# First full hand-synchronised kernel for the cross-attention plus channel-mix layer: five engine programs, a looped two-block round, split-precision scores

A Trainium2 kernel in raw Bass, reviewed for correctness before it was run.

## The reference

~~~python
import numpy as np
import jax
import jax.numpy as jnp
def _softmax(x, axis=-1):
    return jax.nn.softmax(x, axis=axis)
def _gelu(x):
    return jax.nn.gelu(x, approximate=True)
def _silu(x):
    return jax.nn.silu(x)
def _sigmoid(x):
    return jax.nn.sigmoid(x)
def _layernorm(x, axis=-1, eps=1e-05):
    m = jnp.mean(x, axis=axis, keepdims=True)
    v = jnp.var(x, axis=axis, keepdims=True)
    return (x - m) / jnp.sqrt(v + eps)
def _scatter_add(tgt, idx, src, axis=0):
    return tgt.at[idx].add(src)
def _segment_sum(src, seg, n):
    return jax.ops.segment_sum(src, seg, n)
kernel_name = 'mk_xattn_ffn_d1_seqx_r4_625a29'
def setup_inputs(seed: int=0):
    np.random.seed(seed)
    _w = jnp.asarray
    def _rec_inputs():
        import jax
        import jax.numpy as jnp
        _rk = jax.random.key(seed)
        x = -0.0002928 + 1 * jax.random.normal(jax.random.fold_in(_rk, 1), (4, 1024, 256), jnp.float32)
        _lenS = 1024 - jax.random.randint(jax.random.fold_in(_rk, 7), (4,), 0, max(1, 1024 // 4) + 1, jnp.int32)
        _lenS2 = 154 - jax.random.randint(jax.random.fold_in(_rk, 8), (4,), 0, max(1, 154 // 4) + 1, jnp.int32)
        _ctx_1024P = jax.random.normal(jax.random.fold_in(_rk, 11), (4, 16, 256), jnp.float32)
        _ctx_1024c = jax.random.dirichlet(jax.random.fold_in(_rk, 511), 0.3 * jnp.ones((16,), jnp.float32), (4, 154))
        _ctx_1024t = jnp.einsum('bsk,bkd->bsd', _ctx_1024c, _ctx_1024P)
        _ctx_1024t = _ctx_1024t * jax.lax.rsqrt(jnp.mean(jnp.square(_ctx_1024t)) + 1e-12) * 0.953939
        ctx_1024 = -1.39393e-06 + 0.999914 * (_ctx_1024t + 0.3 * jax.random.normal(jax.random.fold_in(_rk, 611), (4, 154, 256), jnp.float32))
        return (x, ctx_1024)
    x, ctx_1024 = _rec_inputs()
    def _L0_xattn_setup():
        import jax, jax.numpy as jnp
        import numpy as np
        NUM_HEADS = 16
        D_MODEL = 256
        HEAD_DIM = D_MODEL // NUM_HEADS
        SCALE = 8.0 / HEAD_DIM
        LN_EPS = 1e-05
        def _layernorm(x, g, b):
            mu = jnp.mean(x, axis=-1, keepdims=True)
            var = jnp.mean(jnp.square(x - mu), axis=-1, keepdims=True)
            return (x - mu) * jax.lax.rsqrt(var + LN_EPS) * g + b
        key = jax.random.key(seed)
        ks = jax.random.split(key, 8)
        B, N, M = (2, 512, 512)
        std = 1.0 / np.sqrt(D_MODEL)
        return {'x1': jax.random.normal(ks[0], (B, N, D_MODEL), jnp.float32), 'x2': jax.random.normal(ks[1], (B, M, D_MODEL), jnp.float32), 'Wq': jax.random.normal(ks[2], (D_MODEL, D_MODEL), jnp.float32) * std, 'Wk': jax.random.normal(ks[3], (D_MODEL, D_MODEL), jnp.float32) * std, 'Wv': jax.random.normal(ks[4], (D_MODEL, D_MODEL), jnp.float32) * std, 'Wp': jax.random.normal(ks[5], (D_MODEL, D_MODEL), jnp.float32) * std, 'bp': jnp.zeros((D_MODEL,), jnp.float32), 'ln_g': jnp.ones((HEAD_DIM,), jnp.float32), 'ln_b': jnp.zeros((HEAD_DIM,), jnp.float32)}
    _L0_xattn_all = _L0_xattn_setup()
    _L0_xattn_in = {k: v for k, v in _L0_xattn_all.items() if k in ('Wq', 'Wk', 'Wv', 'Wp', 'bp', 'ln_g', 'ln_b')}
    del _L0_xattn_all
    def _L0_ffn_setup():
        import jax, jax.numpy as jnp
        import numpy as np
        DIM = 256
        def _reference_tuple_inner(x, W_r, W_k, W_v, mu_r, mu_k):
            B, T, C = x.shape
            x_prev = jnp.concatenate([jnp.zeros((B, 1, C), x.dtype), x[:, :-1, :]], axis=1)
            xr = mu_r * x + (1.0 - mu_r) * x_prev
            xk = mu_k * x + (1.0 - mu_k) * x_prev
            r = jax.nn.sigmoid(jnp.einsum('btc,dc->btd', xr, W_r))
            k = jnp.einsum('btc,dc->btd', xk, W_k)
            k_act = jnp.square(jax.nn.relu(k))
            out = r * jnp.einsum('btc,dc->btd', k_act, W_v)
            new_state = x[:, -1, :]
            return (out, new_state)
        key = jax.random.key(seed)
        ks = jax.random.split(key, 6)
        B, T, C = (8, 512, DIM)
        x = jax.random.normal(ks[0], (B, T, C), dtype=jnp.float32)
        s = 1.0 / np.sqrt(C)
        W_r = jax.random.uniform(ks[1], (C, C), jnp.float32, -s, s)
        W_k = jax.random.uniform(ks[2], (C, C), jnp.float32, -s, s)
        W_v = jax.random.uniform(ks[3], (C, C), jnp.float32, -s, s)
        mu_r = jax.random.uniform(ks[4], (C,), jnp.float32)
        mu_k = jax.random.uniform(ks[5], (C,), jnp.float32)
        return {'x': x, 'W_r': W_r, 'W_k': W_k, 'W_v': W_v, 'mu_r': mu_r, 'mu_k': mu_k}
    _L0_ffn_all = _L0_ffn_setup()
    _L0_ffn_in = {k: v for k, v in _L0_ffn_all.items() if k in ('W_r', 'W_k', 'W_v', 'mu_r', 'mu_k')}
    del _L0_ffn_all
    return {'x': x, 'ctx_1024': ctx_1024, 'L0_xattn_Wq': _L0_xattn_in['Wq'], 'L0_xattn_Wk': _L0_xattn_in['Wk'], 'L0_xattn_Wv': _L0_xattn_in['Wv'], 'L0_xattn_Wp': _L0_xattn_in['Wp'], 'L0_xattn_bp': _L0_xattn_in['bp'], 'L0_xattn_ln_g': _L0_xattn_in['ln_g'], 'L0_xattn_ln_b': _L0_xattn_in['ln_b'], 'L0_ffn_W_r': _L0_ffn_in['W_r'], 'L0_ffn_W_k': _L0_ffn_in['W_k'], 'L0_ffn_W_v': _L0_ffn_in['W_v'], 'L0_ffn_mu_r': _L0_ffn_in['mu_r'], 'L0_ffn_mu_k': _L0_ffn_in['mu_k']}
def reference(x, ctx_1024, L0_xattn_Wq, L0_xattn_Wk, L0_xattn_Wv, L0_xattn_Wp, L0_xattn_bp, L0_xattn_ln_g, L0_xattn_ln_b, L0_ffn_W_r, L0_ffn_W_k, L0_ffn_W_v, L0_ffn_mu_r, L0_ffn_mu_k):
    import jax
    import jax.numpy as jnp
    def _L0_xattn_ref(x1, x2, Wq, Wk, Wv, Wp, bp, ln_g, ln_b):
        import jax, jax.numpy as jnp
        import numpy as np
        NUM_HEADS = 16
        D_MODEL = 256
        HEAD_DIM = D_MODEL // NUM_HEADS
        SCALE = 8.0 / HEAD_DIM
        LN_EPS = 1e-05
        def _layernorm(x, g, b):
            mu = jnp.mean(x, axis=-1, keepdims=True)
            var = jnp.mean(jnp.square(x - mu), axis=-1, keepdims=True)
            return (x - mu) * jax.lax.rsqrt(var + LN_EPS) * g + b
        B, N, C = x1.shape
        M = x2.shape[1]
        H, D = (NUM_HEADS, HEAD_DIM)
        q = (x1 @ Wq.T).reshape(B, N, H, D).transpose(0, 2, 1, 3)
        k = (x2 @ Wk.T).reshape(B, M, H, D).transpose(0, 2, 1, 3)
        v = (x2 @ Wv.T).reshape(B, M, H, D).transpose(0, 2, 1, 3)
        q = _layernorm(q, ln_g, ln_b)
        k = _layernorm(k, ln_g, ln_b)
        q = q * SCALE
        attn = jnp.einsum('bhnd,bhmd->bhnm', q, k)
        attn = jax.nn.softmax(attn, axis=-1)
        out = jnp.einsum('bhnm,bhmd->bhnd', attn, v)
        out = out.transpose(0, 2, 1, 3).reshape(B, N, C)
        return out @ Wp.T + bp
    def _L0_ffn_ref(x, W_r, W_k, W_v, mu_r, mu_k):
        import jax, jax.numpy as jnp
        import numpy as np
        DIM = 256
        def _reference_tuple_inner(x, W_r, W_k, W_v, mu_r, mu_k):
            B, T, C = x.shape
            x_prev = jnp.concatenate([jnp.zeros((B, 1, C), x.dtype), x[:, :-1, :]], axis=1)
            xr = mu_r * x + (1.0 - mu_r) * x_prev
            xk = mu_k * x + (1.0 - mu_k) * x_prev
            r = jax.nn.sigmoid(jnp.einsum('btc,dc->btd', xr, W_r))
            k = jnp.einsum('btc,dc->btd', xk, W_k)
            k_act = jnp.square(jax.nn.relu(k))
            out = r * jnp.einsum('btc,dc->btd', k_act, W_v)
            new_state = x[:, -1, :]
            return (out, new_state)
        return _reference_tuple_inner(x, W_r, W_k, W_v, mu_r, mu_k)[0]
    x = x + _L0_xattn_ref(_layernorm(x, axis=-1), ctx_1024, L0_xattn_Wq, L0_xattn_Wk, L0_xattn_Wv, L0_xattn_Wp, L0_xattn_bp, L0_xattn_ln_g, L0_xattn_ln_b)
    x = x + _L0_ffn_ref(_layernorm(x, axis=-1), L0_ffn_W_r, L0_ffn_W_k, L0_ffn_W_v, L0_ffn_mu_r, L0_ffn_mu_k)
    return x
_drawn_inputs = setup_inputs
def setup_inputs(seed=0):
    import zlib
    import numpy as np
    out = dict(_drawn_inputs(seed))
    spreads = {'L0_xattn_bp': (0.0, 0.1), 'L0_xattn_ln_g': (1.0, 0.2), 'L0_xattn_ln_b': (0.0, 0.324)}
    factors = {'L0_ffn_W_r': 3.42, 'L0_ffn_mu_r': 7.941}
    for name, (base, spread) in spreads.items():
        noise = np.random.default_rng([zlib.crc32(name.encode()), seed]).standard_normal(out[name].shape)
        drawn = base * np.exp(spread * noise) if base else spread * noise
        out[name] = jnp.asarray(drawn.astype(out[name].dtype))
    for name, factor in factors.items():
        out[name] = (out[name] * factor).astype(out[name].dtype)
    return out
~~~

## The kernel

A first version; none has passed the check yet.

The kernel computes the whole layer in eight blocks of 512 tokens. Attention for block t overlaps the query preparation of block t+1 and the output projection and FFN of block t-1. LayerNorm means are folded into centred K and Q weights. Scores run as float32r matmuls over stacked high, low, constant and maximum rows, so one product yields score minus maximum. Every hand-over is an explicit counting semaphore, and blocks 1 to 6 run in a three-trip `Fori`.

~~~python
from contextlib import ExitStack
import numpy as np
import concourse.bass as bass
from concourse import mybir
ALU = mybir.AluOpType
ACT = mybir.ActivationFunctionType
F32 = mybir.dt.float32
F32R = mybir.dt.float32r
I32 = mybir.dt.int32
AX_X = mybir.AxisListType.X
P = 128
B, N, C = 4, 1024, 256
M, H, D = 154, 16, 16
SCALE = 8.0 / D
EPS = 1e-5
T = 512
BLOCKS = B * N // T
J = T // P
KC = C // P
G = H // 2
GROUPS = H // 4
M0, M1 = P, M - P
SLOT = 32
KPAD = M + 6
ROW_HI, ROW_HI2, ROW_LO, ROW_ONE, ROW_MAX, ROWS = 0, 32, 64, 96, 98, 102
WK, WV, WQ, WP, FR, FK, FV = range(7)
NW = 7
AUX_MU_R, AUX_MU_K, AUX_G, AUX_B, AUX_BP, AUX_ID = 0, 2, 4, 20, 36, 36 + C
AUX = AUX_ID + P
def wait(eng, sem, value):
    if isinstance(value, int) and value <= 0:
        return
    eng.wait_ge(sem, value)
class Steps:
    def __init__(self, eng, sem, before):
        self.eng, self.sem, self.before, self.n = eng, sem, before, 0
    def then(self, ins):
        self.n += 1
        ins.then_inc(self.sem, 1)
        self.eng.wait_ge(self.sem, self.before + self.n)
def xattn_ffn(nc, x, context, weights, aux, out):
    x_rows = x.rearrange("(t j p) c -> t p j c", j=J, p=P)
    out_rows = out.rearrange("(t j p) c -> t p j c", j=J, p=P)
    with ExitStack() as stack:
        def sb(name, shape, dt=F32):
            return stack.enter_context(nc.sbuf_tensor(name, shape, dt))
        def ps(name, shape):
            return stack.enter_context(nc.psum_tensor(name, shape, F32))
        def sem(name):
            return stack.enter_context(nc.semaphore(name))
        w = sb("w", [P, KC, NW, C])
        aux_sb = sb("aux_sb", [P, AUX])
        ident = aux_sb[:, AUX_ID:AUX_ID + P]
        minus_half = sb("minus_half", [P, J])
        eps = sb("eps", [P, J])
        spare = sb("spare", [P, 2])
        gs = sb("gs", [P, 2, D])
        wsum = sb("wsum", [P, 2, KC, H])
        cx = sb("cx", [P, KC, 2 * P])
        kb = sb("kb", [P, 2, G, 2, KPAD], F32R)
        kr = sb("kr", [P, 2, G, P], F32R)
        vm = sb("vm", [P, 2, H, SLOT])
        vr = sb("vr", [P, 2, GROUPS, P])
        ks = sb("ks", [P, 2, G, 2, ROWS])
        kf = sb("kf", [P, 2, C])
        kt = sb("kt", [P, 2, C])
        kst = sb("kst", [P, 5, 2 * H])
        x_in = sb("x_in", [P, 2, J, C])
        st = sb("st", [P, 2, J, 6])
        mv = sb("mv", [P, 2, J, 2])
        ve = sb("ve", [P, 2, J])
        rs = sb("rs", [P, 2, J])
        xn = sb("xn", [P, J, C])
        x1t = sb("x1t", [P, KC, T])
        qn = sb("qn", [P, J, C])
        qst = sb("qst", [P, 5, J * H])
        qh = sb("qh", [P, KC, T])
        ql = sb("ql", [P, KC, T])
        xq = sb("xq", [P, 2, G, T], F32R)
        nmax = sb("nmax", [P, J, H])
        cs = sb("cs", [P, J, G, 4])
        ct = sb("ct", [4 * G, T])
        e = sb("e", [P, 10, T])
        osb = sb("osb", [P, 2, T])
        rl = sb("rl", [P, J, 4])
        on = sb("on", [P, J, C])
        ot = sb("ot", [P, KC, T])
        xb = sb("xb", [P, 2, J, C])
        x2 = sb("x2", [P, J, C])
        x2t = sb("x2t", [P, 2, KC, T + 1])
        xd = sb("xd", [P, KC, T])
        xr = sb("xr", [P, KC, T])
        xk = sb("xk", [P, KC, T])
        rt = sb("rt", [P, J, C])
        ps_a = ps("ps_a", [P, 3, T])
        ps_b = ps("ps_b", [P, 2, T])
        ps_o = ps("ps_o", [P, T])
        ps_w = ps("ps_w", [P, 2, T])
        def sems(text):
            return [sem(name) for name in text.split()]
        aux_in, w_in, w_rest_in, cx_in, zeroed, centred, w_steps = sems("aux_in w_in w_rest_in cx_in zeroed centred w_steps")
        x_in_landed, stacked, max_placed = (sems(f"{n}0 {n}1") for n in ("x_landed", "stacked", "max_placed"))
        k_steps, ks_ready, keys_odd = sems("k_steps ks_ready keys_odd")
        mv1_ready, rs1_ready, xn1_ready, x1t_ready, x1t_copied = sems("mv1_ready rs1_ready xn1_ready x1t_ready x1t_copied")
        q_ready, q_squared, q_steps, qn_ready = sems("q_ready q_squared q_steps qn_ready")
        qt_ready, qh_ready, ql_ready = sems("qt_ready qh_ready ql_ready")
        b_ready, b_read = sems("b_ready b_read")
        c_steps, cs_ready, ct_ready, ct_copied = sems("c_steps cs_ready ct_ready ct_copied")
        a_ready, e_ready, o_ready, o_copied, on_t_ready, o_steps, on_ready = sems(
            "a_ready e_ready o_ready o_copied on_t_ready o_steps on_ready")
        ot_ready, ot_copied, y_ready, xb_ready, x2_ready = sems("ot_ready ot_copied y_ready xb_ready x2_ready")
        mv2_ready, rs2_ready, xn2_ready, x2t_ready, x2t_copied = sems("mv2_ready rs2_ready xn2_ready x2t_ready x2t_copied")
        ln1_steps, ln2_steps, p_steps, xd_ready, xr_ready, xk_ready = sems(
            "ln1_steps ln2_steps p_steps xd_ready xr_ready xk_ready")
        ln_steps = (ln1_steps, ln2_steps)
        k2_ready, relu_ready, kact_ready = sems("k2_ready relu_ready kact_ready")
        r_ready, gate_ready, kv2_ready, gated, out_ready, stored, carried = sems(
            "r_ready gate_ready kv2_ready gated out_ready stored carried")
        ZEROED = 13
        KEY_BANKS, MAX_BANKS = 8, J * G
        def banks_before_max(t, b):
            return MAX_BANKS * t + KEY_BANKS * (b + 1)
        def blocks_attended(b, par):
            return b + 1 if par == 0 else b
        block = stack.enter_context(nc.Block())
        def rounds(eng, one_round):
            one_round(0, 0, 0, False, True)
            with eng.Fori(0, (BLOCKS - 2) // 2) as i:
                one_round(2 * i + 1, i + 1, 1, True, True)
                one_round(2 * i + 2, i + 1, 0, True, True)
            one_round(BLOCKS - 1, B, 1, True, False)
        @block.sync
        def _(sp):
            def load_x(t, par):
                wait(sp, xb_ready, t - 1)
                wait(sp, xn1_ready, t - 1)
                sp.dma_start(x_in[:, par], x_rows[t]).then_inc(x_in_landed[par], 16)
            def load_context(b):
                if not (isinstance(b, int) and b == 0):
                    wait(sp, b_ready, banks_before_max(2 * b - 2, b - 1) - KEY_BANKS + 2)
                sp.dma_start(cx[:, :, 0:M], context[b]).then_inc(cx_in, 16)
            def copy_keys(b):
                wait(sp, b_read, banks_before_max(2 * b, b))
                wait(sp, o_ready, GROUPS * 2 * b)
                sp.dma_start(kb[0:ROWS, 1].bitcast(F32), kb[0:ROWS, 0].bitcast(F32)).then_inc(keys_odd, 16)
                sp.dma_start(kr[0:ROWS, 1].bitcast(F32), kr[0:ROWS, 0].bitcast(F32)).then_inc(keys_odd, 16)
                sp.dma_start(vm[:, 1], vm[:, 0]).then_inc(keys_odd, 16)
                sp.dma_start(vr[:, 1], vr[:, 0]).then_inc(keys_odd, 16)
            def stack_queries(t, par):
                wait(sp, a_ready, 5 * GROUPS * (t - 1))
                wait(sp, qh_ready, KC * (t + 1))
                for row, src in ((ROW_HI, qh), (ROW_HI2, qh), (ROW_LO, ql)):
                    if src is ql:
                        wait(sp, ql_ready, KC * (t + 1))
                    for r in range(4):
                        sp.dma_start(xq[row:row + 32, par, r:G:4, :].bitcast(F32),
                                     src[32 * r:32 * r + 32, :, :]).then_inc(stacked[par], 16)
            def place_maxima(t, par):
                wait(sp, ct_copied, t + 1)
                for g in range(G):
                    sp.dma_start(xq[ROW_MAX:ROWS, par, g, :].bitcast(F32),
                                 ct[4 * g:4 * g + 4, :]).then_inc(max_placed[par], 16)
            def store(t):
                wait(sp, out_ready, 2 * (t + 1))
                sp.dma_start(out_rows[t], rt[:, :, :]).then_inc(stored, 16)
            def one_round(t, b, par, finish, prepare):
                if prepare:
                    if par == 1:
                        load_context(b)
                    load_x(t + 1, 1 - par)
                if par == 0:
                    copy_keys(b)
                if prepare:
                    stack_queries(t + 1, 1 - par)
                    place_maxima(t + 1, 1 - par)
                if finish:
                    store(t - 1)
            sp.dma_start(aux_sb[:, :], aux).then_inc(aux_in, 16)
            sp.dma_start(w[:, :, 0:3, :], weights[:, :, 0:3, :]).then_inc(w_in, 16)
            load_x(0, 0)
            sp.wait_ge(zeroed, 1)
            load_context(0)
            sp.dma_start(w[:, :, 3:NW, :], weights[:, :, 3:NW, :]).then_inc(w_rest_in, 16)
            stack_queries(0, 0)
            place_maxima(0, 0)
            rounds(sp, one_round)
            store(BLOCKS - 1)
            sp.wait_ge(stored, 16 * BLOCKS)
        @block.tensor
        def _(pe):
            reader = [None, None]
            def free(hf):
                if reader[hf]:
                    wait(pe, *reader[hf])
            def transpose_tiles(src, hf, done):
                for j in range(J):
                    last = pe.transpose(ps_w[:, hf, P * j:P * j + P], src[:, j, P * hf:P * hf + P], ident)
                last.then_inc(done, 1)
            def project_rows(src, weight, hf, done):
                for j in (2 * hf, 2 * hf + 1):
                    for kc in range(KC):
                        last = pe.matmul(ps_w[:, hf, C * (j % 2):C * (j % 2) + C], src[:, kc, P * j:P * j + P],
                                         w[:, kc, weight, :], start=(kc == 0), stop=(kc == KC - 1))
                last.then_inc(done, 1)
            def x1_transposed(t):
                pe.wait_ge(xn1_ready, t + 1)
                for hf in range(2):
                    free(hf)
                    transpose_tiles(xn, hf, x1t_ready)
                    reader[hf] = (x1t_copied, 2 * t + hf + 1)
            def queries(t):
                pe.wait_ge(x1t_copied, 2 * (t + 1))
                for hf in range(2):
                    free(hf)
                    project_rows(x1t, WQ, hf, q_ready)
                    reader[hf] = (qn_ready, 2 * t + hf + 1)
            def q_transposed(t):
                pe.wait_ge(qn_ready, 2 * (t + 1))
                for hf in range(2):
                    free(hf)
                    transpose_tiles(qn, hf, qt_ready)
                    reader[hf] = (ql_ready, 2 * t + hf + 1)
            def keys(b):
                pe.wait_ge(cx_in, 16 * (b + 1))
                u = banks_before_max(2 * b, b) - KEY_BANKS
                for ch in range(2):
                    wait(pe, b_read, u + ch - 1)
                    for kc in range(KC):
                        last = pe.matmul(ps_b[:, ch, :], cx[:, kc, P * ch:P * ch + P],
                                         w[:, kc, WK:WV + 1, :].rearrange("p a b -> p (a b)"),
                                         start=(kc == 0), stop=(kc == KC - 1))
                    last.then_inc(b_ready, 1)
            def keys_transposed(b):
                u = banks_before_max(2 * b, b) - KEY_BANKS
                pe.wait_ge(ks_ready, b + 1)
                for n in range(2, 6):
                    wait(pe, b_read, u + n - 1)
                    for h in range(4):
                        last = pe.transpose(ps_b[0:ROWS, n % 2, P * h:P * h + P],
                                            ks[:, 0, 2 * (n - 2) + h // 2, h % 2, :], ident)
                    last.then_inc(b_ready, 1)
                for n in range(6, 8):
                    wait(pe, b_read, u + n - 1)
                    for h in range(8):
                        last = pe.matmul(ps_b[0:ROWS, n % 2, SLOT * h:SLOT * h + M1],
                                         ks[0:M1, 1, 4 * (n - 6) + h // 2, h % 2, :],
                                         aux_sb[0:M1, AUX_ID:AUX_ID + M1], start=True, stop=True)
                    last.then_inc(b_ready, 1)
            def score_tile(t, b, par, j):
                u = banks_before_max(t, b) + G * j
                if j == 0:
                    pe.wait_ge(b_read, u)
                    pe.wait_ge(stacked[par], 16 * 12 * (b + 1))
                    if par == 1:
                        pe.wait_ge(keys_odd, 64 * (b + 1))
                for g in range(G):
                    pe.wait_ge(b_read, u + g - 1)
                    pe.matmul(ps_b[:, g % 2, 0:2 * M].rearrange("p (a m) -> p a m", a=2),
                              xq[0:ROW_MAX, par, g, P * j:P * j + P], kb[0:ROW_MAX, par, g, :, 0:M],
                              start=True, stop=True).then_inc(b_ready, 1)
            def maxima_transposed(t):
                pe.wait_ge(cs_ready, t + 1)
                free(0)
                for j in range(J):
                    last = pe.transpose(ps_w[0:4 * G, 0, P * j:P * j + P],
                                        cs[:, j].rearrange("p g q -> p (g q)"), ident)
                last.then_inc(ct_ready, 1)
                reader[0] = (ct_copied, t + 1)
            def attend_unit(t, b, par, n):
                gr, k = n // 5, n % 5
                if n == 0:
                    pe.wait_ge(max_placed[par], 128 * blocks_attended(b, par))
                wait(pe, e_ready, 20 * t + ((-1, 0, -2)[n] if n < 3 else n - 2))
                if k < 4:
                    h = 4 * gr + k
                    last = pe.matmul(ps_a[:, n % 3, :], kb[0:ROWS, par, h // 2, h % 2, 0:M0],
                                     xq[0:ROWS, par, h // 2, :], start=True, stop=True)
                else:
                    for g in (2 * gr, 2 * gr + 1):
                        last = pe.matmul(ps_a[:, n % 3, :], kr[0:ROWS, par, g, :], xq[0:ROWS, par, g, :],
                                         start=(g == 2 * gr), stop=(g == 2 * gr + 1))
                last.then_inc(a_ready, 1)
            def weigh_values(t, par, gr):
                pe.wait_ge(e_ready, 20 * t + 5 * gr + 5)
                wait(pe, on_ready, 4 * t + gr)
                pe.matmul(ps_o[:, :], vr[:, par, gr, :], e[:, (5 * gr + 4) % 10, :], start=True, stop=False,
                          skip_group_check=True)
                for k in range(4):
                    last = pe.matmul(ps_o[SLOT * k:SLOT * k + SLOT, :], vm[:, par, 4 * gr + k, :],
                                     e[:, (5 * gr + k) % 10, :], start=False, stop=True,
                                     skip_group_check=True)
                last.then_inc(o_ready, 1)
            def values_transposed(t, gr):
                pe.wait_ge(o_copied, 4 * t + gr + 1)
                for j in range(J):
                    last = pe.transpose(ps_o[:, P * j:P * j + P], osb[:, gr % 2, P * j:P * j + P], ident)
                last.then_inc(on_t_ready, 1)
            def o_transposed(t):
                pe.wait_ge(on_ready, 4 * (t + 1))
                for hf in range(2):
                    free(hf)
                    transpose_tiles(on, hf, ot_ready)
                    reader[hf] = (ot_copied, 2 * t + hf + 1)
            def out_projection(t):
                pe.wait_ge(ot_copied, 2 * (t + 1))
                for hf in range(2):
                    free(hf)
                    project_rows(ot, WP, hf, y_ready)
                    reader[hf] = (x2_ready, 2 * t + hf + 1)
            def x2_transposed(t):
                pe.wait_ge(xn2_ready, t + 1)
                for hf in range(2):
                    free(hf)
                    transpose_tiles(xn, hf, x2t_ready)
                    reader[hf] = (x2t_copied, 2 * t + hf + 1)
            def ffn_keys(t):
                pe.wait_ge(xk_ready, 2 * (t + 1))
                for hf in range(2):
                    free(hf)
                    for kc in range(KC):
                        last = pe.matmul(ps_w[:, hf, :], w[:, kc, FK, P * hf:P * hf + P], xk[:, kc, :],
                                         start=(kc == 0), stop=(kc == KC - 1))
                    last.then_inc(k2_ready, 1)
                    reader[hf] = (kact_ready, 2 * t + hf + 1)
            def ffn_gate(t):
                pe.wait_ge(xr_ready, 2 * (t + 1))
                for hf in range(2):
                    free(hf)
                    project_rows(xr, FR, hf, r_ready)
                    reader[hf] = (gate_ready, 2 * t + hf + 1)
            def ffn_values(t):
                pe.wait_ge(kact_ready, 2 * (t + 1))
                for hf in range(2):
                    free(hf)
                    project_rows(xd, FV, hf, kv2_ready)
                    reader[hf] = (gated, 2 * t + hf + 1)
            def one_round(t, b, par, finish, prepare):
                def attend(first, last):
                    for n in range(first, last + 1):
                        attend_unit(t, b, par, n)
                reader[0], reader[1] = (ct_copied, t + 1), (gated, 2 * t - 2)
                if finish:
                    o_transposed(t - 1)
                attend(0, 2)
                if finish:
                    out_projection(t - 1)
                if prepare:
                    x1_transposed(t + 1)
                attend(3, 4)
                if prepare:
                    queries(t + 1)
                    if par == 1:
                        keys(b)
                attend(5, 7)
                weigh_values(t, par, 0)
                attend(8, 9)
                values_transposed(t, 0)
                if finish:
                    x2_transposed(t - 1)
                if prepare:
                    q_transposed(t + 1)
                weigh_values(t, par, 1)
                attend(10, 12)
                if prepare and par == 1:
                    keys_transposed(b)
                values_transposed(t, 1)
                if finish:
                    ffn_keys(t - 1)
                attend(13, 14)
                if prepare:
                    score_tile(t + 1, b, 1 - par, 0)
                    score_tile(t + 1, b, 1 - par, 1)
                weigh_values(t, par, 2)
                if finish:
                    ffn_gate(t - 1)
                attend(15, 17)
                values_transposed(t, 2)
                if prepare:
                    score_tile(t + 1, b, 1 - par, 2)
                    score_tile(t + 1, b, 1 - par, 3)
                attend(18, 19)
                if finish:
                    ffn_values(t - 1)
                if prepare:
                    maxima_transposed(t + 1)
                weigh_values(t, par, 3)
                values_transposed(t, 3)
            pe.wait_ge(aux_in, 16)
            pe.wait_ge(centred, 1)
            keys(0)
            x1_transposed(0)
            queries(0)
            q_transposed(0)
            keys_transposed(0)
            for j in range(J):
                score_tile(0, 0, 0, j)
            maxima_transposed(0)
            pe.wait_ge(w_rest_in, 16)
            rounds(pe, one_round)
            last = BLOCKS - 1
            reader[0], reader[1] = (gated, 2 * last - 1), (gated, 2 * last)
            o_transposed(last)
            out_projection(last)
            x2_transposed(last)
            ffn_keys(last)
            ffn_gate(last)
            ffn_values(last)
        @block.scalar
        def _(act):
            def x1_copy(t):
                wait(act, q_ready, 2 * t)
                for hf in range(2):
                    act.wait_ge(x1t_ready, 2 * t + hf + 1)
                    nc.scalar.activation(x1t[:, hf, :], ps_w[:, hf, :], ACT.Copy).then_inc(x1t_copied, 1)
            def q_square(t, b, par):
                wait(act, stacked[1 - par], 192 * stacks_before(b, par))
                for hf in range(2):
                    act.wait_ge(q_ready, 2 * t + hf + 1)
                    nc.scalar.activation(ql[:, hf, :], ps_w[:, hf, :], ACT.Square).then_inc(q_squared, 1)
            def q_high(t):
                for hf in range(2):
                    act.wait_ge(qt_ready, 2 * t + hf + 1)
                    nc.scalar.activation(qh[:, hf, :].bitcast(F32R), ps_w[:, hf, :],
                                         ACT.Copy).then_inc(qh_ready, 1)
            def maxima_copy(t, b, par):
                wait(act, max_placed[1 - par], 128 * stacks_before(b, par))
                act.wait_ge(ct_ready, t + 1)
                nc.scalar.activation(ct[:, :], ps_w[0:4 * G, 0, :], ACT.Copy).then_inc(ct_copied, 1)
            def stacks_before(b, par):
                return b if par == 0 else b + 1
            def exponentials(t, first, last):
                for n in range(first, last + 1):
                    wait(act, o_ready, 4 * t + n // 5 - 1)
                    act.wait_ge(a_ready, 20 * t + n + 1)
                    nc.scalar.activation(e[:, n % 10, :], ps_a[:, n % 3, :], ACT.Exp).then_inc(e_ready, 1)
            def o_copy(t, gr):
                wait(act, on_t_ready, 4 * t + gr - 1)
                act.wait_ge(o_ready, 4 * t + gr + 1)
                nc.scalar.activation(osb[:, gr % 2, :], ps_o[:, :], ACT.Copy).then_inc(o_copied, 1)
            def on_copy(t):
                wait(act, y_ready, 2 * t)
                for hf in range(2):
                    act.wait_ge(ot_ready, 2 * t + hf + 1)
                    nc.scalar.activation(ot[:, hf, :], ps_w[:, hf, :], ACT.Copy).then_inc(ot_copied, 1)
            def x2_copy(t, par):
                wait(act, xk_ready, 2 * t)
                for hf in range(2):
                    act.wait_ge(x2t_ready, 2 * t + hf + 1)
                    if par == 0:
                        nc.scalar.activation(x2t[:, 1, hf, 0:1], ps_w[:, hf, T - 1:T], ACT.Copy)
                    nc.scalar.activation(x2t[:, par, hf, 1:T + 1], ps_w[:, hf, :],
                                         ACT.Copy).then_inc(x2t_copied, 1)
            def ffn_relu(t):
                for hf in range(2):
                    act.wait_ge(k2_ready, 2 * t + hf + 1)
                    nc.scalar.activation(xd[:, hf, :], ps_w[:, hf, :], ACT.Relu).then_inc(relu_ready, 1)
            def ffn_tanh(t):
                wait(act, stored, 16 * t)
                for hf in range(2):
                    act.wait_ge(r_ready, 2 * t + hf + 1)
                    nc.scalar.activation(rt[:, 2 * hf:2 * hf + 2, :].rearrange("p j c -> p (j c)"),
                                         ps_w[:, hf, :], ACT.Tanh, scale=0.5).then_inc(gate_ready, 1)
            def one_round(t, b, par, finish, prepare):
                if finish:
                    on_copy(t - 1)
                exponentials(t, 0, 2)
                if prepare:
                    x1_copy(t + 1)
                exponentials(t, 3, 4)
                if prepare:
                    q_square(t + 1, b, 1 - par)
                exponentials(t, 5, 7)
                o_copy(t, 0)
                exponentials(t, 8, 9)
                if finish:
                    x2_copy(t - 1, 1 - par)
                if prepare:
                    q_high(t + 1)
                o_copy(t, 1)
                exponentials(t, 10, 12)
                if finish:
                    ffn_relu(t - 1)
                exponentials(t, 13, 14)
                o_copy(t, 2)
                if finish:
                    ffn_tanh(t - 1)
                exponentials(t, 15, 19)
                if prepare:
                    maxima_copy(t + 1, b, 1 - par)
                o_copy(t, 3)
            x1_copy(0)
            q_square(0, 0, 0)
            q_high(0)
            maxima_copy(0, 0, 0)
            rounds(act, one_round)
            last = BLOCKS - 1
            on_copy(last)
            x2_copy(last, 1)
            ffn_relu(last)
            ffn_tanh(last)
        @block.vector
        def _(dve):
            Q_STEPS, K_STEPS, X_STEPS = 13, 22, 2
            def heads(ap):
                return ap.rearrange("p (h d) -> p h d", d=D)
            def spread(ap, n):
                return ap.unsqueeze(2).broadcast_to([P, n, D])
            def rsqrt_of_variance(steps, buf):
                v, h, y, a, squares = (buf[:, n, :] for n in range(5))
                steps.then(dve.tensor_scalar(v, squares, 1.0 / D, EPS, ALU.mult, ALU.add))
                steps.then(dve.tensor_scalar(h, v, -0.5, None, ALU.mult))
                steps.then(dve.tensor_scalar(y.bitcast(I32), v.bitcast(I32), -0.5, float(0x5F3759DF),
                                             ALU.mult, ALU.add))
                for _ in range(3):
                    steps.then(dve.tensor_tensor(a, y, y, ALU.mult))
                    steps.then(dve.tensor_tensor(a, a, h, ALU.mult))
                    steps.then(dve.scalar_tensor_tensor(y, a, 1.5, y, ALU.add, ALU.mult))
            def row_statistics(which, t, src, done):
                steps = Steps(dve, ln_steps[which], t)
                for j in range(J):
                    last = dve.bn_stats(st[:, which, j, :], src[:, j, :])
                steps.then(last)
                wait(dve, (rs1_ready, rs2_ready)[which], t)
                dve.memset(spare[:, :], 0.0)
                for j in range(J):
                    last = dve.bn_aggr(mv[:, which, j, :], st[:, which, j, :])
                last.then_inc(done, 1)
            def normalize_rows(which, src, done):
                for j in range(J):
                    last = dve.tensor_scalar(xn[:, j, :], src[:, j, :], mv[:, which, j, 0:1],
                                             rs[:, which, j:j + 1], ALU.subtract, ALU.mult)
                last.then_inc(done, 1)
            def norm1(t, b, par):
                dve.wait_ge(x_in_landed[par], 16 * (b + 1))
                row_statistics(0, t, x_in[:, par], mv1_ready)
                dve.wait_ge(rs1_ready, t + 1)
                wait(dve, x2t_ready, 2 * (t - 2))
                wait(dve, x1t_ready, 2 * t)
                normalize_rows(0, x_in[:, par], xn1_ready)
            def norm2_statistics(t):
                dve.wait_ge(x2_ready, 2 * (t + 1))
                row_statistics(1, t, x2, mv2_ready)
            def norm2(t):
                dve.wait_ge(rs2_ready, t + 1)
                dve.wait_ge(x1t_ready, 2 * (min(t + 3, BLOCKS) if isinstance(t, int) else t + 3))
                wait(dve, x2t_ready, 2 * t)
                normalize_rows(1, x2, xn2_ready)
            def queries(t):
                steps = Steps(dve, q_steps, Q_STEPS * t)
                dve.wait_ge(q_squared, 2 * (t + 1))
                steps.then(dve.tensor_reduce(qst[:, 4, :], ql[:, :, :].rearrange("p a (h d) -> p (a h) d", d=D),
                                             AX_X, ALU.add))
                rsqrt_of_variance(steps, qst)
                wait(dve, qt_ready, 2 * t)
                for hf in range(2):
                    dve.tensor_tensor(heads(qn[:, 2 * hf:2 * hf + 2, :].rearrange("p j c -> p (j c)")),
                                      heads(ps_w[:, hf, :]),
                                      spread(qst[:, 2, 2 * H * hf:2 * H * hf + 2 * H], 2 * H),
                                      ALU.mult).then_inc(qn_ready, 1)
                assert steps.n == Q_STEPS
            def q_low(t):
                for hf in range(2):
                    dve.wait_ge(qh_ready, 2 * t + hf + 1)
                    dve.tensor_tensor(ql[:, hf, :].bitcast(F32R), ps_w[:, hf, :], qh[:, hf, :],
                                      ALU.subtract).then_inc(ql_ready, 1)
            def keys(b):
                steps = Steps(dve, k_steps, K_STEPS * b)
                u = banks_before_max(2 * b, b) - KEY_BANKS
                g, bb = (aux_sb[:, a:a + D].unsqueeze(1).broadcast_to([P, 2 * H, D]) for a in (AUX_G, AUX_B))
                gsc, bsc = (gs[:, n, :].unsqueeze(1).broadcast_to([P, 2 * H, D]) for n in range(2))
                kh, kth = (t_[:, :, :].rearrange("p a (h d) -> p (a h) d", d=D) for t_ in (kf, kt))
                dve.wait_ge(b_ready, u + 2)
                steps.then(dve.tensor_copy(kf[:, :, :], ps_b[:, :, 0:C]))
                wait(dve, o_ready, GROUPS * (2 * b - 1))
                wait(dve, keys_odd, 64 * b)
                dve.tensor_copy(vm[:, 0, :, 0:D], heads(ps_b[:, 0, C:2 * C]))
                for k in range(4):
                    last = dve.tensor_copy(
                        vr[SLOT * k:SLOT * k + M1, 0, :, SLOT * k:SLOT * k + D],
                        ps_b[0:M1, 1, C:2 * C].rearrange("p (a k d) -> p a k d", k=4, d=D)[:, :, k, :])
                last.then_inc(b_read, 2)
                steps.then(dve.tensor_tensor(kt[:, :, :], kf[:, :, :], kf[:, :, :], ALU.mult))
                steps.then(dve.tensor_reduce(kst[:, 4, :], kth, AX_X, ALU.add))
                rsqrt_of_variance(steps, kst)
                steps.then(dve.tensor_tensor(kh, kh, spread(kst[:, 2, :], 2 * H), ALU.mult))
                steps.then(dve.tensor_tensor(kh, kh, g, ALU.mult))
                steps.then(dve.tensor_tensor(kh, kh, bb, ALU.add))
                steps.then(dve.tensor_tensor(kth, kh, bsc, ALU.mult))
                steps.then(dve.tensor_reduce(kst[:, 4, :], kth, AX_X, ALU.add))
                steps.then(dve.tensor_tensor(kth, kh, gsc, ALU.mult))
                def rows(j, first, n):
                    return ks[:, :, :, j, first:first + n].rearrange("p a g n -> p (a g) n")
                def of_head(ap, j):
                    return ap.rearrange("p (g j) n -> p g j n", j=2)[:, :, j, :]
                const = kst[:, 4, :].unsqueeze(2)
                for j in range(2):
                    for row in (ROW_HI, ROW_LO):
                        dve.tensor_copy(rows(j, row + D * j, D).bitcast(F32R), of_head(kth, j))
                    last = dve.tensor_copy(rows(j, ROW_ONE, 1).bitcast(F32R), of_head(const, j))
                steps.then(last)
                for j in range(2):
                    dve.tensor_tensor(rows(j, ROW_HI2 + D * j, D).bitcast(F32R), of_head(kth, j),
                                      rows(j, ROW_HI + D * j, D), ALU.subtract)
                    last = dve.tensor_tensor(rows(j, ROW_ONE + 1, 1).bitcast(F32R), of_head(const, j),
                                             rows(j, ROW_ONE, 1), ALU.subtract)
                last.then_inc(ks_ready, 1)
                assert steps.n == K_STEPS
            def keys_stacked(b):
                u = banks_before_max(2 * b, b) - KEY_BANKS
                wait(dve, a_ready, 20 * (2 * b - 1))
                for n in range(2, 6):
                    dve.wait_ge(b_ready, u + n + 1)
                    g = 2 * (n - 2)
                    dve.tensor_copy(kb[0:ROWS, 0, g:g + 2, :, 0:M0].rearrange("p g j m -> p (g j) m"),
                                    ps_b[0:ROWS, n % 2, :].rearrange("p (h m) -> p h m", m=P)).then_inc(b_read, 1)
                for n in range(6, 8):
                    dve.wait_ge(b_ready, u + n + 1)
                    g = 4 * (n - 6)
                    rest = ps_b[0:ROWS, n % 2, 0:8 * SLOT].rearrange("p (g j m) -> p g j m", g=4, j=2)
                    dve.tensor_copy(kb[0:ROWS, 0, g:g + 4, :, M0:M].rearrange("p g j m -> p (g j) m"),
                                    ps_b[0:ROWS, n % 2, 0:8 * SLOT].rearrange("p (h m) -> p h m", m=SLOT)[:, :, 0:M1])
                    for odd in range(2):
                        slots = kr[0:ROWS, 0, g + odd:g + 4:2, 2 * SLOT * odd:2 * SLOT * odd + 2 * SLOT]
                        last = dve.tensor_copy(slots.rearrange("p g (j m) -> p g j m", j=2)[:, :, :, 0:M1],
                                               rest[:, odd:4:2, :, 0:M1])
                    last.then_inc(b_read, 1)
            def maxima(t, b, j):
                u = banks_before_max(t, b) + G * j
                for g in range(G):
                    dve.wait_ge(b_ready, u + g + 1)
                    dve.tensor_reduce(nmax[:, j, 2 * g:2 * g + 2],
                                      ps_b[:, g % 2, 0:2 * M].rearrange("p (a m) -> p a m", a=2),
                                      AX_X, ALU.max, negate=True).then_inc(b_read, 1)
            def maxima_split(t, b):
                dve.wait_ge(b_read, banks_before_max(t, b) + MAX_BANKS)
                wait(dve, ct_ready, t)
                by_head = nmax[:, :, :].rearrange("p j (g a) -> p j g a", a=2)
                for a in range(2):
                    last = dve.tensor_copy(cs[:, :, :, 2 * a].bitcast(F32R), by_head[:, :, :, a])
                last.then_inc(c_steps, 1)
                dve.wait_ge(c_steps, t + 1)
                for a in range(2):
                    last = dve.tensor_tensor(cs[:, :, :, 2 * a + 1].bitcast(F32R), by_head[:, :, :, a],
                                             cs[:, :, :, 2 * a], ALU.subtract)
                last.then_inc(cs_ready, 1)
            def divide(t, gr):
                dve.wait_ge(on_t_ready, 4 * t + gr + 1)
                by_slot = ps_o[:, :].rearrange("p (j k d) -> p j k d", k=4, d=SLOT)
                dve.reciprocal(rl[:, :, :], by_slot[:, :, :, D]).then_inc(o_steps, 1)
                dve.wait_ge(o_steps, 4 * t + gr + 1)
                wait(dve, ot_ready, 2 * t)
                dve.tensor_tensor(on[:, :, 4 * D * gr:4 * D * gr + 4 * D].rearrange("p j (k d) -> p j k d", d=D),
                                  by_slot[:, :, :, 0:D], rl[:, :, :].unsqueeze(3).broadcast_to([P, J, 4, D]),
                                  ALU.mult).then_inc(on_ready, 1)
            def residual(t, par):
                dve.wait_ge(xb_ready, t + 1)
                for hf in range(2):
                    dve.wait_ge(y_ready, 2 * t + hf + 1)
                    dve.tensor_tensor(x2[:, 2 * hf:2 * hf + 2, :].rearrange("p j c -> p (j c)"), ps_w[:, hf, :],
                                      xb[:, par, 2 * hf:2 * hf + 2, :].rearrange("p j c -> p (j c)"),
                                      ALU.add).then_inc(x2_ready, 1)
            def mix(t, par):
                steps = Steps(dve, xd_ready, X_STEPS * t)
                wait(dve, kv2_ready, 2 * t)
                wait(dve, r_ready, 2 * t)
                wait(dve, k2_ready, 2 * t)
                for hf in range(2):
                    dve.wait_ge(x2t_copied, 2 * t + hf + 1)
                    now, before = x2t[:, par, hf, 1:T + 1], x2t[:, par, hf, 0:T]
                    steps.then(dve.tensor_tensor(xd[:, hf, :], now, before, ALU.subtract))
                    dve.scalar_tensor_tensor(xr[:, hf, :], xd[:, hf, :], aux_sb[:, AUX_MU_R + hf:AUX_MU_R + hf + 1],
                                             before, ALU.mult, ALU.add).then_inc(xr_ready, 1)
                    dve.scalar_tensor_tensor(xk[:, hf, :], xd[:, hf, :], aux_sb[:, AUX_MU_K + hf:AUX_MU_K + hf + 1],
                                             before, ALU.mult, ALU.add).then_inc(xk_ready, 1)
            def ffn_square(t):
                for hf in range(2):
                    dve.wait_ge(relu_ready, 2 * t + hf + 1)
                    dve.tensor_tensor(xd[:, hf, :], ps_w[:, hf, :], xd[:, hf, :], ALU.mult).then_inc(kact_ready, 1)
            def combine(t):
                dve.wait_ge(gate_ready, 2 * (t + 1))
                for hf in range(2):
                    dve.wait_ge(kv2_ready, 2 * t + hf + 1)
                    half = rt[:, 2 * hf:2 * hf + 2, :].rearrange("p j c -> p (j c)")
                    dve.scalar_tensor_tensor(half, half, 1.0, ps_w[:, hf, :], ALU.add, ALU.mult).then_inc(gated, 1)
                for hf in range(2):
                    dve.wait_ge(gated, 2 * t + hf + 1)
                    half = rt[:, 2 * hf:2 * hf + 2, :].rearrange("p j c -> p (j c)")
                    dve.scalar_tensor_tensor(half, half, 0.5, x2[:, 2 * hf:2 * hf + 2, :].rearrange("p j c -> p (j c)"),
                                             ALU.mult, ALU.add).then_inc(out_ready, 1)
            def one_round(t, b, par, finish, prepare):
                if prepare:
                    norm1(t + 1, b, 1 - par)
                if finish:
                    residual(t - 1, 1 - par)
                    norm2_statistics(t - 1)
                if prepare:
                    queries(t + 1)
                if finish:
                    norm2(t - 1)
                if prepare and par == 1:
                    keys(b)
                divide(t, 0)
                if prepare:
                    q_low(t + 1)
                if finish:
                    mix(t - 1, 1 - par)
                if prepare and par == 1:
                    keys_stacked(b)
                divide(t, 1)
                if finish:
                    ffn_square(t - 1)
                if prepare:
                    maxima(t + 1, b, 0)
                    maxima(t + 1, b, 1)
                divide(t, 2)
                if prepare:
                    maxima(t + 1, b, 2)
                    maxima(t + 1, b, 3)
                    maxima_split(t + 1, b)
                if finish:
                    combine(t - 1)
                divide(t, 3)
            dve.wait_ge(w_in, 16)
            for n, weight in enumerate((WK, WQ)):
                for kc in range(KC):
                    last = dve.tensor_reduce(wsum[:, n, kc, :], heads(w[:, kc, weight, :]), AX_X, ALU.add)
            last.then_inc(w_steps, 1)
            dve.wait_ge(w_steps, 1)
            for n, weight in enumerate((WK, WQ)):
                for kc in range(KC):
                    last = dve.scalar_tensor_tensor(heads(w[:, kc, weight, :]), spread(wsum[:, n, kc, :], H), -1.0 / D,
                                                    heads(w[:, kc, weight, :]), ALU.mult, ALU.add)
            last.then_inc(centred, 1)
            dve.wait_ge(aux_in, 16)
            dve.tensor_scalar(gs[:, 0, :], aux_sb[:, AUX_G:AUX_G + D], SCALE, None, ALU.mult)
            dve.tensor_scalar(gs[:, 1, :], aux_sb[:, AUX_B:AUX_B + D], SCALE, None, ALU.mult).then_inc(w_steps, 1)
            dve.wait_ge(w_steps, 2)
            dve.memset(ks[:, :, :, :, :], 0.0).then_inc(w_steps, 1)
            dve.memset(xq[ROW_ONE:ROW_MAX, 0].bitcast(F32), 1.0)
            dve.memset(kb[:, 0].bitcast(F32), 0.0)
            dve.wait_ge(w_steps, 3)
            for j in range(2):
                last = dve.memset(ks[:, :, :, j, ROW_MAX + 2 * j:ROW_MAX + 2 * j + 2], 1.0)
            last.then_inc(w_steps, 1)
            dve.wait_ge(w_steps, 4)
            dve.wait_ge(zeroed, ZEROED)
            norm1(0, 0, 0)
            keys(0)
            queries(0)
            q_low(0)
            keys_stacked(0)
            for j in range(J):
                maxima(0, 0, j)
            maxima_split(0, 0)
            rounds(dve, one_round)
            last = BLOCKS - 1
            residual(last, 1)
            norm2_statistics(last)
            norm2(last)
            mix(last, 1)
            ffn_square(last)
            combine(last)
        @block.gpsimd
        def _(pool):
            def rstd(which, t, ready, done, steps_sem):
                pool.wait_ge(ready, t + 1)
                steps = Steps(pool, steps_sem, t)
                wait(pool, (xn1_ready, xn2_ready)[which], t)
                steps.then(pool.tensor_tensor(ve[:, which, :], mv[:, which, :, 1], eps[:, :], ALU.add))
                pool.tensor_tensor(rs[:, which, :], ve[:, which, :], minus_half[:, :], ALU.pow).then_inc(done, 1)
            def with_bias(t, b, par):
                wait(pool, x2_ready, 2 * (t - 1))
                pool.wait_ge(x_in_landed[par], 16 * (b + 1))
                pool.tensor_tensor(xb[:, par], x_in[:, par],
                                   aux_sb[:, AUX_BP:AUX_BP + C].unsqueeze(1).broadcast_to([P, J, C]),
                                   ALU.add).then_inc(xb_ready, 1)
            def one_round(t, b, par, finish, prepare):
                if prepare:
                    rstd(0, t + 1, mv1_ready, rs1_ready, p_steps)
                if finish:
                    rstd(1, t - 1, mv2_ready, rs2_ready, carried)
                if prepare:
                    with_bias(t + 1, b, 1 - par)
            steps = Steps(pool, zeroed, 0)
            steps.then(pool.memset(cx[:, :, M:2 * P], 0.0))
            steps.then(pool.memset(eps[:, :], EPS))
            steps.then(pool.memset(minus_half[:, :], -0.5))
            steps.then(pool.memset(vm[:, 0], 0.0))
            steps.then(pool.memset(vm[:, 0, :, D:D + 1], 1.0))
            steps.then(pool.memset(vr[:, 0], 0.0))
            for k in range(4):
                steps.then(pool.memset(vr[SLOT * k:SLOT * k + M1, 0, :, SLOT * k + D:SLOT * k + D + 1], 1.0))
            steps.then(pool.memset(kr[:, 0].bitcast(F32), 0.0))
            steps.then(pool.memset(x2t[:, 0, :, 0:1], 0.0))
            steps.then(pool.memset(xq[ROW_ONE:ROW_MAX, 1].bitcast(F32), 1.0))
            assert steps.n == ZEROED
            pool.wait_ge(aux_in, 16)
            rstd(0, 0, mv1_ready, rs1_ready, p_steps)
            with_bias(0, 0, 0)
            rounds(pool, one_round)
            rstd(1, BLOCKS - 1, mv2_ready, rs2_ready, carried)
def kernel(x, ctx_1024, L0_xattn_Wq, L0_xattn_Wk, L0_xattn_Wv, L0_xattn_Wp, L0_xattn_bp, L0_xattn_ln_g,
           L0_xattn_ln_b, L0_ffn_W_r, L0_ffn_W_k, L0_ffn_W_v, L0_ffn_mu_r, L0_ffn_mu_k):
    import concourse.bacc as bacc
    from concourse.bass_utils import run_bass_kernel_spmd
    def spread(row):
        return np.broadcast_to(np.asarray(row)[None, :], (P, row.shape[0]))
    def column(vector):
        return np.asarray(vector).reshape(KC, P).T
    stacked = np.stack([np.asarray(m).T for m in (L0_xattn_Wk, L0_xattn_Wv, L0_xattn_Wq, L0_xattn_Wp,
                                                  L0_ffn_W_r, L0_ffn_W_k, L0_ffn_W_v)])
    arrays = {
        "x": np.ascontiguousarray(np.asarray(x).reshape(B * N, C)),
        "context": np.ascontiguousarray(np.asarray(ctx_1024).reshape(B, M, KC, P).transpose(0, 3, 2, 1)),
        "weights": np.ascontiguousarray(stacked.reshape(NW, KC, P, C).transpose(2, 1, 0, 3)),
        "aux": np.ascontiguousarray(np.concatenate(
            [column(L0_ffn_mu_r), column(L0_ffn_mu_k), spread(L0_xattn_ln_g), spread(L0_xattn_ln_b),
             spread(L0_xattn_bp), np.eye(P, dtype=np.float32)], axis=1)),
    }
    nc = bacc.Bacc("TRN2", target_bir_lowering=False, num_devices=1)
    args = [nc.dram_tensor(name, a.shape, mybir.dt.from_np(a.dtype), kind="ExternalInput").ap()
            for name, a in arrays.items()]
    out = nc.dram_tensor("out", (B * N, C), F32, kind="ExternalOutput").ap()
    xattn_ffn(nc, *args, out)
    result = run_bass_kernel_spmd(nc, [arrays], core_ids=[0])
    return result.results[0]["out"].reshape(B, N, C)
~~~

## The check

The check is the build for the chip, then a run in the instruction-level simulator with its race detector on. The run must end, and the outputs must be finite and agree with the reference within bounds. The ways it can end:

A. it passes
B. a data race: two accesses to the same memory (SBUF, PSUM or DRAM) that nothing orders, a PSUM bank conflict among them
C. a semaphore race: a wait that different increments can meet, or an increment or clear that is not ordered with a wait and can change what the wait sees
D. deadlock or hang: instructions wait on each other for ever, whether the build finds the cycle, the simulator stops, or the run times out
E. NaN or inf turns up in an output or on the way
F. wrong values: finite, but they differ from the reference by more than the check allows
G. a read of memory that was never written or still holds another tile's data, or an access out of bounds
H. the build refuses the kernel: no space, an operand or instruction that the hardware rules do not allow, or a check of the builder such as low-precision accumulation
I. the chip stops the program with an error

## The review, before the run

**Space.** The SBUF tensors sum to 208,712 bytes per partition. The Trainium skill's SBUF page leaves about 208 KiB (212,992) after the descriptor scratch, so they fit with about 4 KiB spare. PSUM is 3+2+1+2 = 8 banks exactly. There are 67 semaphores.

**`ps_w`, the busiest buffer.** Each PE use calls `free(hf)` on the last reader. At a round's start the code resets `reader` to `(ct_copied, t + 1), (gated, 2 * t - 2)`. This matches `maxima_transposed(t)` on bank 0 and `ffn_values(t-2)` on bank 1. For t = 0 and 1 the `gated` wait is empty. There bank 1 was last read by `q_low`, and PE has already passed `stacked`, which follows `ql_ready`. Safe. ACT and DVE never read one bank together, because `q_squared`, `qh_ready` and `relu_ready` separate them.

**`ps_b`.** A batch uses 8 key banks, then 32 score banks per block. `keys(b)` starts at u = 72b, which equals 64b + 8b banks already issued. All starts are even, so `n % 2` and `g % 2` agree with the global index. `b_read` gets 2+4+2 = 8 per batch from DVE.

**`ps_a`, `e`, `ps_o`.** The waits `(-1, 0, -2)[n]` match units 18, 19 and 17 of the previous block. `e` slot n%10 waits on `o_ready` 4t + n//5 - 1, which is the group two back. `ps_o` goes PE, ACT, PE, DVE under `o_ready`, `o_copied`, `on_t_ready` and `on_ready`. The start matmul covers all four quadrants before the 32-row accumulations.

**Keys, two copies.** `copy_keys(b)` waits for all eight key banks and `o_ready` 8b, so block 2b-1 no longer reads copy 1. `keys(b)` waits `keys_odd` 64b and `o_ready` 4(2b-1) before rewriting `vm[:, 0]`. `keys_stacked` adds `a_ready` 20(2b-1).

**`xn`, shared by both norms.** norm1(t) waits `x2t_ready` 2(t-2) and `x1t_ready` 2t. norm2(t) waits `x1t_ready` 2(t+3), capped at 16 for integer t. Both are right at the ends.

**`xq`, `qh`, `ql`, `ct`.** Stacking waits `a_ready` 20(t-1). `q_square` waits for the previous block's 192 increments. `stacks_before` gives b or b+1, as parity needs. Waits on shared DMA semaphores are for full batches: 192, 128 or 64.

**`x2t`, `xd`, `rt`.** The carried column is written on even blocks after `xk_ready` 2t. `mix` waits `kv2_ready`, `r_ready` and `k2_ready`. `rt` waits `stored`.

**Step counts.** Q is 1+12 = 13, K is 22, X is 2 and the Pool memsets are 13. All agree with the constants.

**Deadlock.** One round traced over all engines closes in order. The tightest spot is PE `keys_transposed`, which waits on DVE `keys_stacked`. DVE gets there after `divide(t, 0)`, `q_low` and `mix`, all fed by earlier PE and ACT work. SP's `place_maxima` needs only `ct_copied`, which does not depend on SP's later work.

**Uninitialised reads.** `cx` padding, `ks`, `kb`, `kr`, `vm`, `vr`, the ones rows and column 0 of `x2t` are all set, and DVE waits `zeroed` 13. Padded key slots give exp(0) = 1 times a zero value row.

**Numerics.** Only low-times-low is dropped from the scores. The bias term sits in rows 96 and 97. tanh(x/2) rebuilds the sigmoid, and three Newton steps give the inverse root.

**Least trust.** This goes to what the build accepts. `last.then_inc(b_read, 2)` is a compute increment other than 1. `ALU.pow` runs on Pool as a `tensor_tensor`. float32r operands `xq` and `kb` are written through `.bitcast(F32)`, `xq` wholly and `kb` partly. Many waits take register expressions. The output slice at partition 96 is legal by the skill's tensor-engine page. A second doubt is a race detector that takes bounding ranges, because the `w[:, :, 3:NW, :]` load interleaves with the weights being centred. The bytes themselves are disjoint.

A 0.60, B 0.09, C 0.03, D 0.04, E 0.02, F 0.06, G 0.02, H 0.13, I 0.01

Forecast: A.

## The result

The version passed the check.

## Why

The check ended with agreeing outputs, so the build, ordering and numerics all held. No earlier try is shown and no wait was removed in a run. The explanations below come from the code, and every "would have" is not run.

**`ps_w` across rounds.** The `Fori` body is traced once, so the Python list `reader` cannot carry a correct value from one trip to the next. `reader[0], reader[1] = (ct_copied, t + 1), (gated, 2 * t - 2)` restates it at every round. Bank 0 was last written by `maxima_transposed(t)`. From t = 2 on, bank 1 was last written by `ffn_values(t - 2)`, and `combine(t - 2)` gives `gated` its increment number 2t-2 after reading it. Without the reset, the first round of a later trip would wait for a count left over from tracing, so the wait in `free` would not guard the bank there. Bank 1 is also covered by another route: `o_transposed(t - 1)` waits `on_ready` 4t, which `divide(t - 1, 3)` raises after `combine(t - 2)` in DVE order.

**`ps_b` counting.** Before key batch b, 64b score banks and 8b key banks have gone by, so u = 72b. That is even, so `ch`, `n % 2` and `g % 2` name the right bank. Each use waits for `b_read` at its own index minus one, which frees the bank used two steps earlier. DVE supplies 2, 4 and 2 increments per batch. Dropping to 1 in `last.then_inc(b_read, 2)` would leave later waits one short.

**`xn`, shared by both norms.** `norm2(t)` waits `2 * (min(t + 3, BLOCKS) if isinstance(t, int) else t + 3)`. In round 7 it handles block 6, and without the cap it would wait for 18 while `x1t_ready` ends at 16. That would hang. Inside the loop the largest value is t = 5, which gives exactly 16.

**Two key copies.** `copy_keys(b)` waits `o_ready` 8b before overwriting copy 1. DVE `keys(b)` waits `keys_odd` 64b before touching copy 0, so the copying DMAs have finished reading. The second wait states that dependence directly. It is also implied by `b_ready` u + 2, because PE waits `keys_odd` 64b in `score_tile` for block 2b-1 before it issues `keys(b)`.

**Shared DMA semaphores.** `stacked`, `max_placed` and `keys_odd` are waited at full batches of 192, 128 and 64. The next batch on the same semaphore also cannot start early. `stack_queries` waits `a_ready` 20(t-1), so block t-2 has attended, which required its own batch. Both halves are needed.

**Accumulation in one bank.** The Trainium skill's page "PSUM — Partial Sum Buffer" says a starting matmul clears the written-bits of the whole bank in the quadrants it writes. `project_rows` puts two groups in one bank but keeps `kc` innermost, so one group ends before the next starts. Swapping the loops would make the first group's second product overwrite its sum. In `weigh_values` the start covers all 128 partitions, and the four 32-row products then only add.

**Deadlock.** In PE order `x2_transposed(t - 1)` and `q_transposed(t + 1)` stand before `keys_transposed(b)`. In DVE order `divide(t, 0)`, `q_low(t + 1)` and `mix(t - 1)` stand before `keys_stacked(b)`. PE's key transposes wait for DVE to drain banks, and what DVE needs first was issued earlier on PE. At the end of the round, `ffn_values` precedes `maxima_transposed` on PE, and `combine` follows `maxima_split` on DVE, so that pair also runs forward.

**Numerics.** Queries, keys and maxima are split into rounded high and residual parts. One product therefore carries three of the four partial products plus constant and maximum. The result does not show how much margin this leaves, nor which waits are redundant.

## On a chip

No chip run is shown. The pass leaves open the chip's own accuracy for Exp, Tanh and the float32r products, and whether hardware timing exposes an ordering the simulator does not model. This rests on nothing shown beyond the code.

## The review in hindsight

The forecast was right. The most useful step was turning counters into numbers: u = 72b, the previous units 18, 19 and 17 behind `(-1, 0, -2)[n]`, and the step constants 13, 22 and 2. The space sum of 208,712 bytes and the 67 semaphores also check out. The build doubts it ranked first, such as `b_read` by 2 and `ALU.pow` on Pool, were fair to hold open and were settled only by the check.

Three places are thinner than they read. "For t = 0 and 1 the `gated` wait is empty" is exact only for t = 0. At t = 1 the value is a register expression, so `wait` emits an instruction with value 0, which is met at once. "One round traced over all engines closes in order" gives one PE and DVE spot and a remark on SP's `place_maxima`, but no trace of the end of the round, where `combine` and `maxima_transposed` meet. "Waits on shared DMA semaphores are for full batches" names half of the condition; the review lists the `a_ready` 20(t-1) wait but does not say that it keeps a later batch from starting early. None of these changed the outcome.

## What to carry to other kernels

In a loop whose body is traced once, check that host-side bookkeeping is restated in terms of the loop variable, and evaluate each wait at the first, last and peeled trips. For a DMA semaphore shared by several transfers, check both that the wait takes the full batch and that the next batch cannot begin before that wait has passed or its issuer knows that the counted batch has landed. Where two accumulation groups that each have a starting matmul share a PSUM bank and a quadrant, check that one finishes before the other starts.
